# Pacing the Pool engine's indirect DMA issues against the attention logits loop in the three GAT layers

A Trainium2 kernel in raw Bass, reviewed for correctness before it was run.

## The reference

~~~python
import numpy as np
import jax
import jax.numpy as jnp
def _softmax(x, axis=-1):
    return jax.nn.softmax(x, axis=axis)
def _gelu(x):
    return jax.nn.gelu(x, approximate=True)
def _silu(x):
    return jax.nn.silu(x)
def _sigmoid(x):
    return jax.nn.sigmoid(x)
def _layernorm(x, axis=-1, eps=1e-05):
    m = jnp.mean(x, axis=axis, keepdims=True)
    v = jnp.var(x, axis=axis, keepdims=True)
    return (x - m) / jnp.sqrt(v + eps)
def _scatter_add(tgt, idx, src, axis=0):
    return tgt.at[idx].add(src)
def _segment_sum(src, seg, n):
    return jax.ops.segment_sum(src, seg, n)
kernel_name = 'mk_gnn_preln_d4_gnn_r16_e114c2'
def setup_inputs(seed: int=0):
    np.random.seed(seed)
    _w = jnp.asarray
    def _rec_inputs():
        import jax
        import jax.numpy as jnp
        _gk = jax.random.key(seed)
        x = -0.000202 + 1 * jax.random.normal(jax.random.fold_in(_gk, 1), (6250, 128), jnp.float32)
        src = jax.random.randint(jax.random.fold_in(_gk, 2), (100000,), 0, 6250, jnp.int32)
        dst = jax.random.randint(jax.random.fold_in(_gk, 3), (100000,), 0, 6250, jnp.int32)
        _o = jnp.argsort(dst, stable=True)
        src = src[_o]
        dst = dst[_o]
        edge_attr_128 = jax.random.uniform(jax.random.fold_in(_gk, 13), (100000, 128), jnp.float32, 0.0, 1)
        edge_attr_3 = 0.000669165 + 0.999965 * jax.random.normal(jax.random.fold_in(_gk, 14), (100000, 3), jnp.float32)
        edge_weight = jax.random.uniform(jax.random.fold_in(_gk, 16), (100000,), jnp.float32, 0.0, 4.99999)
        return (x, src, dst, edge_attr_128, edge_attr_3, edge_weight)
    x, src, dst, edge_attr_128, edge_attr_3, edge_weight = _rec_inputs()
    def _L0_gnn_setup():
        import jax, jax.numpy as jnp
        import numpy as np
        N_NODES = 3125
        IN_DIM = 128
        OUT_DIM = 128
        N_EDGES = 50000
        key = jax.random.key(seed)
        k_x, k_e, k_ws, k_wn = jax.random.split(key, 4)
        x = jax.random.normal(k_x, (N_NODES, IN_DIM), dtype=jnp.float32)
        edge_index = jax.random.randint(k_e, (2, N_EDGES), 0, N_NODES, dtype=jnp.int64)
        lim = 1.0 / np.sqrt(IN_DIM)
        W_self = jax.random.uniform(k_ws, (OUT_DIM, IN_DIM), jnp.float32, -lim, lim)
        W_neigh = jax.random.uniform(k_wn, (OUT_DIM, IN_DIM), jnp.float32, -lim, lim)
        bias = jnp.zeros((OUT_DIM,), jnp.float32)
        return {'x': x, 'edge_index': edge_index, 'W_self': W_self, 'W_neigh': W_neigh, 'bias': bias}
    _L0_gnn_all = _L0_gnn_setup()
    _L0_gnn_in = {k: v for k, v in _L0_gnn_all.items() if k in ('W_self', 'W_neigh', 'bias')}
    del _L0_gnn_all
    def _L1_gnn_setup():
        import jax, jax.numpy as jnp
        import numpy as np
        IN_FEATS = 128
        OUT_FEATS = 128
        N_NODES = 1250
        N_EDGES = 40000
        R_MIN, R_MAX = (0.0, 5.0)
        LN2 = 0.6931471805599453
        def ssp(x):
            return jax.nn.softplus(x) - LN2
        key = jax.random.key(seed)
        ks = jax.random.split(key, 12)
        h = jax.random.normal(ks[0], (N_NODES, IN_FEATS), dtype=jnp.float32)
        edge_feat = jax.random.uniform(ks[1], (N_EDGES, IN_FEATS), dtype=jnp.float32)
        dist = jax.random.uniform(ks[2], (N_EDGES,), dtype=jnp.float32) * R_MAX
        src = jax.random.randint(ks[3], (N_EDGES,), 0, N_NODES)
        dst = jax.random.randint(ks[4], (N_EDGES,), 0, N_NODES)
        s = 0.1
        W1 = jax.random.normal(ks[5], (IN_FEATS, IN_FEATS), dtype=jnp.float32) * s
        b1 = jnp.zeros((IN_FEATS,), dtype=jnp.float32)
        W2 = jax.random.normal(ks[6], (IN_FEATS, IN_FEATS), dtype=jnp.float32) * s
        b2 = jnp.zeros((IN_FEATS,), dtype=jnp.float32)
        W3 = jax.random.normal(ks[7], (IN_FEATS, OUT_FEATS), dtype=jnp.float32) * s
        b3 = jnp.zeros((OUT_FEATS,), dtype=jnp.float32)
        return {'h': h, 'edge_feat': edge_feat, 'dist': dist, 'src': src, 'dst': dst, 'W1': W1, 'b1': b1, 'W2': W2, 'b2': b2, 'W3': W3, 'b3': b3}
    _L1_gnn_all = _L1_gnn_setup()
    _L1_gnn_in = {k: v for k, v in _L1_gnn_all.items() if k in ('W1', 'b1', 'W2', 'b2', 'W3', 'b3')}
    del _L1_gnn_all
    def _L2_gnn_setup():
        import jax, jax.numpy as jnp
        import numpy as np
        N_NODES = 6250
        N_EDGES = 100000
        D = 128
        N_LAYERS = 3
        def _sage_layer(x, src, dst, Wl, Wr, bias, n_nodes):
            msg_sum = jax.ops.segment_sum(x[src], dst, num_segments=n_nodes)
            cnt = jax.ops.segment_sum(jnp.ones((src.shape[0], 1), x.dtype), dst, num_segments=n_nodes)
            mean = msg_sum / jnp.maximum(cnt, 1.0)
            return mean @ Wl + x @ Wr + bias
        key = jax.random.key(seed)
        k1, k2, k3, k4, k5 = jax.random.split(key, 5)
        scale = 1.0 / np.sqrt(D)
        x = jax.random.normal(k1, (N_NODES, D), dtype=jnp.float32)
        edge_index = jax.random.randint(k2, (2, N_EDGES), 0, N_NODES, dtype=jnp.int64)
        W_agg = jax.random.normal(k3, (N_LAYERS, D, D), dtype=jnp.float32) * scale
        W_root = jax.random.normal(k4, (N_LAYERS, D, D), dtype=jnp.float32) * scale
        b = jax.random.normal(k5, (N_LAYERS, D), dtype=jnp.float32) * scale
        return {'x': x, 'edge_index': edge_index, 'W_agg': W_agg, 'W_root': W_root, 'b': b}
    _L2_gnn_all = _L2_gnn_setup()
    _L2_gnn_in = {k: v for k, v in _L2_gnn_all.items() if k in ('W_agg', 'W_root', 'b')}
    del _L2_gnn_all
    def _L3_gnn_setup():
        import jax, jax.numpy as jnp
        import numpy as np
        N, E, IN, H, ED = (3125, 50000, 128, 128, 3)
        EPS = 1e-05
        def _gat_conv(x, src, dst, ea, W, a_src, a_dst, We, a_edge, bias):
            n = x.shape[0]
            loops = jnp.arange(n, dtype=src.dtype)
            s = jnp.concatenate([src, loops])
            d = jnp.concatenate([dst, loops])
            ea_full = jnp.concatenate([ea, jnp.broadcast_to(ea.mean(0), (n, ea.shape[1]))], 0)
            h = x @ W
            al_s = h @ a_src
            al_d = h @ a_dst
            al_e = ea_full @ We @ a_edge
            alpha = jax.nn.leaky_relu(al_s[s] + al_d[d] + al_e, 0.2)
            amax = jax.ops.segment_max(alpha, d, num_segments=n)
            ex = jnp.exp(alpha - amax[d])
            denom = jax.ops.segment_sum(ex, d, num_segments=n)
            coef = ex / (denom[d] + 1e-16)
            out = jax.ops.segment_sum(h[s] * coef[:, None], d, num_segments=n)
            return out + bias
        def _bn(x, gamma, beta):
            mu = x.mean(0)
            var = ((x - mu) ** 2).mean(0)
            return (x - mu) * jax.lax.rsqrt(var + EPS) * gamma + beta
        key = jax.random.key(seed)
        ks = jax.random.split(key, 40)
        inp = {'x': jax.random.normal(ks[0], (N, IN), jnp.float32), 'edge_index': jax.random.randint(ks[1], (2, E), 0, N, dtype=jnp.int32), 'batch': jnp.zeros((N,), jnp.int32), 'edge_attr': jax.random.normal(ks[2], (E, ED), jnp.float32)}
        i = 3
        for l, cin in ((1, IN), (2, H), (3, H)):
            s = 1.0 / np.sqrt(cin)
            inp[f'W{l}'] = jax.random.normal(ks[i], (cin, H), jnp.float32) * s
            i += 1
            inp[f'as{l}'] = jax.random.normal(ks[i], (H,), jnp.float32) * 0.1
            i += 1
            inp[f'ad{l}'] = jax.random.normal(ks[i], (H,), jnp.float32) * 0.1
            i += 1
            inp[f'We{l}'] = jax.random.normal(ks[i], (ED, H), jnp.float32) * 0.5
            i += 1
            inp[f'ae{l}'] = jax.random.normal(ks[i], (H,), jnp.float32) * 0.1
            i += 1
            inp[f'b{l}'] = jnp.zeros((H,), jnp.float32)
            inp[f'g{l}'] = jnp.ones((H,), jnp.float32)
            inp[f'be{l}'] = jnp.zeros((H,), jnp.float32)
        return inp
    _L3_gnn_all = _L3_gnn_setup()
    _L3_gnn_in = {k: v for k, v in _L3_gnn_all.items() if k in ('W1', 'as1', 'ad1', 'We1', 'ae1', 'b1', 'g1', 'be1', 'W2', 'as2', 'ad2', 'We2', 'ae2', 'b2', 'g2', 'be2', 'W3', 'as3', 'ad3', 'We3', 'ae3', 'b3', 'g3', 'be3')}
    del _L3_gnn_all
    return {'x': x, 'src': src, 'dst': dst, 'edge_attr_128': edge_attr_128, 'edge_attr_3': edge_attr_3, 'edge_weight': edge_weight, 'L0_gnn_W_self': _L0_gnn_in['W_self'], 'L0_gnn_W_neigh': _L0_gnn_in['W_neigh'], 'L0_gnn_bias': _L0_gnn_in['bias'], 'L1_gnn_W1': _L1_gnn_in['W1'], 'L1_gnn_b1': _L1_gnn_in['b1'], 'L1_gnn_W2': _L1_gnn_in['W2'], 'L1_gnn_b2': _L1_gnn_in['b2'], 'L1_gnn_W3': _L1_gnn_in['W3'], 'L1_gnn_b3': _L1_gnn_in['b3'], 'L2_gnn_W_agg': _L2_gnn_in['W_agg'], 'L2_gnn_W_root': _L2_gnn_in['W_root'], 'L2_gnn_b': _L2_gnn_in['b'], 'L3_gnn_W1': _L3_gnn_in['W1'], 'L3_gnn_as1': _L3_gnn_in['as1'], 'L3_gnn_ad1': _L3_gnn_in['ad1'], 'L3_gnn_We1': _L3_gnn_in['We1'], 'L3_gnn_ae1': _L3_gnn_in['ae1'], 'L3_gnn_b1': _L3_gnn_in['b1'], 'L3_gnn_g1': _L3_gnn_in['g1'], 'L3_gnn_be1': _L3_gnn_in['be1'], 'L3_gnn_W2': _L3_gnn_in['W2'], 'L3_gnn_as2': _L3_gnn_in['as2'], 'L3_gnn_ad2': _L3_gnn_in['ad2'], 'L3_gnn_We2': _L3_gnn_in['We2'], 'L3_gnn_ae2': _L3_gnn_in['ae2'], 'L3_gnn_b2': _L3_gnn_in['b2'], 'L3_gnn_g2': _L3_gnn_in['g2'], 'L3_gnn_be2': _L3_gnn_in['be2'], 'L3_gnn_W3': _L3_gnn_in['W3'], 'L3_gnn_as3': _L3_gnn_in['as3'], 'L3_gnn_ad3': _L3_gnn_in['ad3'], 'L3_gnn_We3': _L3_gnn_in['We3'], 'L3_gnn_ae3': _L3_gnn_in['ae3'], 'L3_gnn_b3': _L3_gnn_in['b3'], 'L3_gnn_g3': _L3_gnn_in['g3'], 'L3_gnn_be3': _L3_gnn_in['be3']}
def reference(x, src, dst, edge_attr_128, edge_attr_3, edge_weight, L0_gnn_W_self, L0_gnn_W_neigh, L0_gnn_bias, L1_gnn_W1, L1_gnn_b1, L1_gnn_W2, L1_gnn_b2, L1_gnn_W3, L1_gnn_b3, L2_gnn_W_agg, L2_gnn_W_root, L2_gnn_b, L3_gnn_W1, L3_gnn_as1, L3_gnn_ad1, L3_gnn_We1, L3_gnn_ae1, L3_gnn_b1, L3_gnn_g1, L3_gnn_be1, L3_gnn_W2, L3_gnn_as2, L3_gnn_ad2, L3_gnn_We2, L3_gnn_ae2, L3_gnn_b2, L3_gnn_g2, L3_gnn_be2, L3_gnn_W3, L3_gnn_as3, L3_gnn_ad3, L3_gnn_We3, L3_gnn_ae3, L3_gnn_b3, L3_gnn_g3, L3_gnn_be3):
    import jax
    import jax.numpy as jnp
    def _L0_gnn_ref(x, edge_index, W_self, W_neigh, bias):
        import jax, jax.numpy as jnp
        import numpy as np
        N_NODES = 3125
        IN_DIM = 128
        OUT_DIM = 128
        N_EDGES = 50000
        n_nodes = x.shape[0]
        src, dst = (edge_index[0], edge_index[1])
        agg = jax.ops.segment_sum(x[src], dst, num_segments=n_nodes)
        count = jax.ops.segment_sum(jnp.ones((src.shape[0],), x.dtype), dst, num_segments=n_nodes)
        agg = agg / jnp.maximum(count, 1.0)[:, None]
        h = x @ W_self.T + agg @ W_neigh.T + bias
        return jax.nn.relu(h)
    def _L1_gnn_ref(h, edge_feat, dist, src, dst, W1, b1, W2, b2, W3, b3):
        import jax, jax.numpy as jnp
        import numpy as np
        IN_FEATS = 128
        OUT_FEATS = 128
        N_NODES = 1250
        N_EDGES = 40000
        R_MIN, R_MAX = (0.0, 5.0)
        LN2 = 0.6931471805599453
        def ssp(x):
            return jax.nn.softplus(x) - LN2
        n_nodes = h.shape[0]
        centers = jnp.linspace(R_MIN, R_MAX, IN_FEATS, dtype=jnp.float32)
        delta = (R_MAX - R_MIN) / (IN_FEATS - 1)
        coeff = -0.5 / (delta * delta)
        bf = jnp.exp(coeff * (dist[:, None] - centers[None, :]) ** 2)
        bf = ssp(bf @ W1 + b1)
        bf = ssp(bf @ W2 + b2)
        cut = jnp.where(dist < R_MAX, 0.5 * (jnp.cos(jnp.pi * dist / R_MAX) + 1.0), 0.0)
        msg = h[src] * edge_feat * bf * cut[:, None]
        agg = jax.ops.segment_prod(msg, dst, num_segments=n_nodes)
        out = ssp(agg @ W3 + b3)
        return out
    def _L2_gnn_ref(x, edge_index, W_agg, W_root, b):
        import jax, jax.numpy as jnp
        import numpy as np
        N_NODES = 6250
        N_EDGES = 100000
        D = 128
        N_LAYERS = 3
        def _sage_layer(x, src, dst, Wl, Wr, bias, n_nodes):
            msg_sum = jax.ops.segment_sum(x[src], dst, num_segments=n_nodes)
            cnt = jax.ops.segment_sum(jnp.ones((src.shape[0], 1), x.dtype), dst, num_segments=n_nodes)
            mean = msg_sum / jnp.maximum(cnt, 1.0)
            return mean @ Wl + x @ Wr + bias
        src, dst = (edge_index[0], edge_index[1])
        n = x.shape[0]
        for i in range(N_LAYERS - 1):
            x = _sage_layer(x, src, dst, W_agg[i], W_root[i], b[i], n)
            x = jax.nn.relu(x)
        x = _sage_layer(x, src, dst, W_agg[-1], W_root[-1], b[-1], n)
        return x
    def _L3_gnn_ref(x, edge_index, batch, edge_attr, W1, as1, ad1, We1, ae1, b1, g1, be1, W2, as2, ad2, We2, ae2, b2, g2, be2, W3, as3, ad3, We3, ae3, b3, g3, be3):
        import jax, jax.numpy as jnp
        import numpy as np
        N, E, IN, H, ED = (3125, 50000, 128, 128, 3)
        EPS = 1e-05
        def _gat_conv(x, src, dst, ea, W, a_src, a_dst, We, a_edge, bias):
            n = x.shape[0]
            loops = jnp.arange(n, dtype=src.dtype)
            s = jnp.concatenate([src, loops])
            d = jnp.concatenate([dst, loops])
            ea_full = jnp.concatenate([ea, jnp.broadcast_to(ea.mean(0), (n, ea.shape[1]))], 0)
            h = x @ W
            al_s = h @ a_src
            al_d = h @ a_dst
            al_e = ea_full @ We @ a_edge
            alpha = jax.nn.leaky_relu(al_s[s] + al_d[d] + al_e, 0.2)
            amax = jax.ops.segment_max(alpha, d, num_segments=n)
            ex = jnp.exp(alpha - amax[d])
            denom = jax.ops.segment_sum(ex, d, num_segments=n)
            coef = ex / (denom[d] + 1e-16)
            out = jax.ops.segment_sum(h[s] * coef[:, None], d, num_segments=n)
            return out + bias
        def _bn(x, gamma, beta):
            mu = x.mean(0)
            var = ((x - mu) ** 2).mean(0)
            return (x - mu) * jax.lax.rsqrt(var + EPS) * gamma + beta
        src, dst = (edge_index[0], edge_index[1])
        h = _gat_conv(x, src, dst, edge_attr, W1, as1, ad1, We1, ae1, b1)
        h = _bn(jax.nn.leaky_relu(h, 0.01), g1, be1)
        h = _gat_conv(h, src, dst, edge_attr, W2, as2, ad2, We2, ae2, b2)
        h = _bn(jax.nn.leaky_relu(h, 0.01), g2, be2)
        h = _gat_conv(h, src, dst, edge_attr, W3, as3, ad3, We3, ae3, b3)
        h = _bn(jax.nn.leaky_relu(h, 0.01), g3, be3)
        return h
    edge_index = jnp.stack([src, dst])
    batch0 = jnp.zeros((6250,), jnp.int32)
    h = jnp.maximum(_layernorm(x, axis=-1), 0.0)
    x = x + _L0_gnn_ref(h, edge_index, L0_gnn_W_self, L0_gnn_W_neigh, L0_gnn_bias)
    h = jnp.maximum(_layernorm(x, axis=-1), 0.0)
    x = x + _L1_gnn_ref(h, edge_attr_128, edge_weight, src, dst, L1_gnn_W1, L1_gnn_b1, L1_gnn_W2, L1_gnn_b2, L1_gnn_W3, L1_gnn_b3)
    h = jnp.maximum(_layernorm(x, axis=-1), 0.0)
    x = x + _L2_gnn_ref(h, edge_index, L2_gnn_W_agg, L2_gnn_W_root, L2_gnn_b)
    h = jnp.maximum(_layernorm(x, axis=-1), 0.0)
    x = x + _L3_gnn_ref(h, edge_index, batch0, edge_attr_3, L3_gnn_W1, L3_gnn_as1, L3_gnn_ad1, L3_gnn_We1, L3_gnn_ae1, L3_gnn_b1, L3_gnn_g1, L3_gnn_be1, L3_gnn_W2, L3_gnn_as2, L3_gnn_ad2, L3_gnn_We2, L3_gnn_ae2, L3_gnn_b2, L3_gnn_g2, L3_gnn_be2, L3_gnn_W3, L3_gnn_as3, L3_gnn_ad3, L3_gnn_We3, L3_gnn_ae3, L3_gnn_b3, L3_gnn_g3, L3_gnn_be3)
    return x
_drawn_inputs = setup_inputs
def setup_inputs(seed=0):
    import zlib
    import numpy as np
    out = dict(_drawn_inputs(seed))
    spreads = {'L0_gnn_bias': (0.0, 0.1),
     'L1_gnn_b1': (0.0, 0.8),
     'L1_gnn_b2': (0.0, 0.8),
     'L1_gnn_b3': (0.0, 0.1),
     'L3_gnn_b1': (0.0, 0.1),
     'L3_gnn_g1': (1.0, 0.2),
     'L3_gnn_be1': (0.0, 0.1),
     'L3_gnn_b2': (0.0, 0.1),
     'L3_gnn_g2': (1.0, 0.2),
     'L3_gnn_be2': (0.0, 0.1),
     'L3_gnn_b3': (0.0, 0.1),
     'L3_gnn_g3': (1.0, 0.2),
     'L3_gnn_be3': (0.0, 0.1)}
    factors = {'edge_attr_128': 8.0,
     'edge_weight': 8.0,
     'L1_gnn_W1': 8.0,
     'L1_gnn_W2': 8.0,
     'L1_gnn_W3': 8.0}
    for name, (base, spread) in spreads.items():
        noise = np.random.default_rng([zlib.crc32(name.encode()), seed]).standard_normal(out[name].shape)
        drawn = base * np.exp(spread * noise) if base else spread * noise
        out[name] = jnp.asarray(drawn.astype(out[name].dtype))
    for name, factor in factors.items():
        out[name] = (out[name] * factor).astype(out[name].dtype)
    return out
~~~

## The kernel before

This version passed the check below.

Parts that the change does not touch are left out, as marked.

~~~python
from contextlib import ExitStack
import numpy as np
import concourse.bass as bass
from concourse import mybir
ALU = mybir.AluOpType
ACT = mybir.ActivationFunctionType
F32 = mybir.dt.float32
I32 = mybir.dt.int32
BF16 = mybir.dt.bfloat16
I16 = mybir.dt.int16
U16 = mybir.dt.uint16
AX = mybir.AxisListType
P = 128
N, E, D = 6250, 100000, 128
NT = -(-N // P)
NPAD = NT * P
NLAST = N - (NT - 1) * P
CH = 4
NCH = -(-NT // CH)
CW = CH * D
WA = D + 2
PAIRS = -(-NCH // 2)
ET = 784
EPAD = ET * P
HT = 8
BT = 2 * HT
ITERS = ET // BT
BE = BT * P
HE = HT * P
BODY_HALVES = 2 * ITERS
TB = 112
NB = ET // TB
ACCW = 6400
SROWS = E - (P - 1) * ET
BIGPOS = float(1 << 20)
HUGE = 1.0e30
LN2 = 0.6931471805599453
R_MAX = 5.0
DELTA = R_MAX / (D - 1)
COEFF = -0.5 / (DELTA * DELTA)
EPS = 1e-5
MAGIC = 12582912.0
K = 8
NG = ET // HT
RT = -(-E // P)
LT = RT - (NG - 1) * HT
LH = 4
SG = 34
FG = NG - SG
GROUP_WORDS = HT * D
STAGE_AFTER = {5: (4, 7, 9, 11), 6: (-1, 2, 4, 6, 9, 11), 7: (-1, 2, 4, 6, 9, 11)}
SCATTER_AFTER = 8
GATHER_LAST_AT = NG - 6
COUNT_FROM = 16
FACTS_AT = COUNT_FROM + NG // 2
PERM_FROM = FACTS_AT + 4
PERM_BLOCKS = 4
PERMS = -(-NT // PERM_BLOCKS)
LATE = PERM_FROM + PERMS + 2
PW = 512
PIECES = EPAD // PW
DIST_SLOTS = 3
SAGE = (0, 2, 3, 4)
DENSE = (3, 4)
GAT = (5, 6, 7)
GATHERED = (0, 1, 2, 5, 6, 7)
WN = 8
MASKW = NT * WN
WINDOWS = ET
STEPS = ET + WINDOWS - 1
SLABW = 64
SLABS = WINDOWS * WN // SLABW
SLAB_WORDS = NT * SLABW
LOAD_REGS = 8
BANKS = 4
FIRST_BANK = 3
PLAN_FROM = 2
STEP_FROM = 9
LEAD = 6
FIRST_KEY = 44
TILES_TURNED = 4
TILES_COPIED = 3
RING = 8
UNIT_TILES = 7
UNITS = NT // UNIT_TILES
UNIT_WORDS = CW * UNIT_TILES
SLOTS = 4
PLANS = -(-(STEPS + 1) // PW)
ALL_PLANS = PLANS + -(-WINDOWS // PW)
AHEAD = 4
def build(nc, a, out):
    ds = bass.ds
    with ExitStack() as ctx:
        def sb(name, shape, dt=F32):
            return ctx.enter_context(nc.sbuf_tensor(name, shape, dt))
        def sem(name):
            return ctx.enter_context(nc.semaphore(name))
        def sems(name, n):
            return [sem(f"{name}{i}") for i in range(n)]
        def dram(name, shape, dt=F32):
            return nc.dram_tensor(name, shape, dt, kind="Internal").ap()
        table = [dram("table0", (NPAD, D)), dram("table1", (NPAD, D))]
        perm_rows = dram("perm_rows", (P, NT * D))
        flat_bf = dram("flat_bf", (7, EPAD), BF16)
        soft_rows = dram("soft_rows", (P, EPAD))
        prod_rows = dram("prod_rows", (EPAD, D))
        at_first = dram("at_first", (EPAD, 2))
        at_last = dram("at_last", (EPAD, 2))
        staged = dram("staged", (P, SG * GROUP_WORDS))
        al_flat = dram("al_flat", (EPAD,))
        ex_flat = dram("ex_flat", (EPAD,))
        dst_tiles = dram("dst_tiles", (P, ET), I32)
        adjacency = dram("adjacency", (P, SLABS * SLAB_WORDS))
        X = sb("X", [P, NT * D])
        H = sb("H", [P, ACCW])
        GT = sb("GT", [P, 2 * NT * D])
        G, T = GT[:, 0:NT * D], GT[:, NT * D:2 * NT * D]
        acc = sb("acc", [P, ACCW])
        RO = sb("RO", [P, 2 * BT, D])
        rows, onehot = RO[:, 0:BT, :], RO[:, BT:2 * BT, :]
        iota_coli = sb("iota_coli", [P, 1], I32)
        src_t = sb("src_t", [P, ET], I32)
        srchi_t = sb("srchi_t", [P, ET])
        loc_t = sb("loc_t", [P, ET])
        als_bf = sb("als_bf", [P, 3 * NT], BF16)
        shared = sb("shared", [P, 2 * ET + 2 * PW])
        ex_t, als_t = shared[:, 0:ET], shared[:, ET:2 * ET]
        same_s = sb("same_s", [P, ET])
        last_s = sb("last_s", [P, ET])
        seg0_row = sb("seg0_row", [1, ET], I32)
        vecs = sb("vecs", [P, 20 * D])
        mats = sb("mats", [P, 14 * D])
        iota_row = sb("iota_row", [P, D])
        iota_col = sb("iota_col", [P, 1])
        iota_int = sb("iota_int", [P, D], I32)
        ident = sb("ident", [P, P])
        before = sb("before", [P, P])
        ones = sb("ones", [P, P])
        ones_bf = sb("ones_bf", [3, P], BF16)
        pick_keep = sb("pick_keep", [6, P], BF16)
        pick_start = sb("pick_start", [6, P], BF16)
        affine = sb("affine", [P, 6])
        mid = sb("mid", [P, 2 * CW])
        moments = sb("moments", [P, CH * 6])
        norm = sb("norm", [P, 2 * NT])
        bn = sb("bn", [P, 6 * D])
        plocal = sb("plocal", [P, NT])
        count = sb("count", [P, NT])
        rank0_row = sb("rank0_row", [1, NT], I32)
        firstpos = sb("firstpos", [P, NT], I32)
        lastpos = sb("lastpos", [P, NT], I32)
        rcount = sb("rcount", [P, NT])
        small = sb("small", [P, 8 * NT])
        nd = sb("nd", [P, NT * 2])
        cols = sb("cols", [P, 64])
        edge_cols = sb("edge_cols", [P, 2], I32)
        carry_cols = sb("carry_cols", [P, 2])
        work = sb("work", [P, PW])
        carry_row = work[0:1, 0:4 * P]
        carry_in = sb("carry_in", [P, 1])
        bias_cols = sb("bias_cols", [P, 4])
        PS = ctx.enter_context(nc.psum_tensor("PS", [P, 8 * 512], F32))
        iota_ps = PS[:, 8 * 512 - D:8 * 512]
        def bank(b, w=512):
            return PS[:, b * 512:b * 512 + w]
        X3 = X[:].rearrange("p (t f) -> p t f", f=D)
        G3 = G.rearrange("p (t f) -> p t f", f=D)
        T3 = T.rearrange("p (t f) -> p t f", f=D)
        H3 = H[:, 0:NT * D].rearrange("p (t f) -> p t f", f=D)
        acc3 = acc[:, 0:NT * D].rearrange("p (t f) -> p t f", f=D)
        stage = onehot.rearrange("p a b -> p (a b)")
        def tiles_of(c):
            return range(c * CH, min(NT, (c + 1) * CH))
        def width(c):
            return len(tiles_of(c)) * D
        def chunk(buf3, c):
            return buf3[:, c * CH:c * CH + len(tiles_of(c)), :]
        def flat(buf, c):
            return buf[:, c * CW:c * CW + width(c)]
        def per_node(cols, c):
            n = len(tiles_of(c))
            return cols[:, c * CH:c * CH + n].unsqueeze(2).broadcast_to([P, n, D])
        def as_tiles(ap):
            return ap.rearrange("p (t f) -> p t f", f=D)
        def by_rank(c):
            return PS[:, c % 2 * 512:c % 2 * 512 + width(c)]
        def by_rank_stage(c):
            return stage[:, c % 2 * CW:c % 2 * CW + width(c)]
        def by_node(c):
            return PS[:, (2 + c % 2) * 512:(2 + c % 2) * 512 + width(c)]
        chunk_moments = bn[:, 0:6 * NCH]
        fold_cols = bn[:, 6 * NCH:6 * NCH + 8]
        mean_col, var_col, scale_col, shift_col, as_shift, ad_shift = (fold_cols[:, i:i + 1] for i in range(6))
        scale_wide, shift_wide = bn[:, 2 * D:3 * D], bn[:, 3 * D:4 * D]
        shifted_ps, shifted_a_ps = PS[:, 1536:1536 + D], PS[:, 1536 + D:1536 + D + 2]
        scale_row_ps, shift_row_ps = PS[:, 1536:1536 + D], PS[:, 1536 + D:1536 + 2 * D]
        bias_ps, own_weight_ps = PS[:, 3072:3072 + D], PS[:, 3072 + D:3072 + D + NT]
        def stat_at(c):
            at = 2560 + c % 2 * 512
            return PS[:, at:at + width(c)]
        def nodes_in(c):
            return min(N - c * CH * P, width(c))
        def turned_at(k, c):
            if k == 2:
                at = 1536
            else:
                at = 2048 if k in SAGE else 2560 + c % 2 * 512
            return PS[:, at:at + width(c)]
        def product_at(k, c):
            if k == 2:
                at = 2048
            else:
                at = 2560 if k in SAGE else c % 2 * 512
            return PS[:, at:at + width(c)]
        def chunks_beside(c):
            return range(max(0, 2 * c), min(NCH, 2 * c + 2))
        def wide_products(c):
            at = c % 2 * 1024
            return PS[:, at:at + 1024].rearrange("p (b w) -> p b w", b=2)[:, :, 0:2 * WA]\
                .rearrange("p b (j f) -> p b j f", f=WA)
        def mid_at(c):
# ... lines 222 to 258 left out
        VEC = ["L0_gnn_bias", "L1_gnn_b3", "L2_0", "L2_1", "L2_2"]
# ... lines 260 to 264 left out
        MAT = ["ws_raw", "wn_raw", "ws", "wn", "W1", "W2", "W3", "agg0", "agg1", "agg2",
# ... lines 266 to 277 left out
        V = {n: i for i, n in enumerate(VEC)}
        M = {n: i for i, n in enumerate(MAT)}
# ... lines 280 to 329 left out
        HALF_PI, NEGC, ASUM, VV, AMEAN, ALLSAME, NOLAST, PENALL, EPSC = 0, 1, 2, 5, 14, 17, 18, 19, 20
        AMN, EDGE, THIRTY = 22, 25, 40
# ... lines 332 to 376 left out
        def mask_slot(i):
            j = i % (RING // 2)
            if i % RING < RING // 2:
                at = 2 * ET + j * MASKW // 2
                return shared[:, at:at + MASKW // 2].bitcast(BF16)
            return cut_rows[:, j * MASKW:(j + 1) * MASKW]
        def slab(q):
# ... lines 384 to 486 left out
        lo_hot = sems("lo_hot", 2)
        al_rows = sems("al_rows", 2)
        al_done = sems("al_done", 2)
        turn_out = sem("turn_out")
# ... lines 491 to 544 left out
        def gather_signal(g, j):
            return gathered_end if g == NG - 1 and j >= LH else gathered[g % 2]
        def staged_by(l, g):
            return staged_out[g % 2], 16 * (g // 2 + 1 + l * SG // 2)
        def hold(eng):
            eng.nop(nofuse=True)
        def stepper(eng, own):
# ... lines 552 to 556 left out
            return step
        ctx.enter_context(nc.allow_non_contiguous_dma(reason="a few hundred single words at the start"))
        block = ctx.enter_context(nc.Block())
        @block.sync
        def _(sp):
# ... lines 562 to 696 left out
                            sp.wait_ge(nodes_ready, (turn[2] + 1) * NCH)
                            sp.wait_ge(h_chunks, 3 * NCH + 2)
                        elif n == 2:
                            sp.wait_ge(h_chunks, 3 * NCH + 9)
                        elif n >= SLOTS:
                            sp.wait_ge(units_used, n - SLOTS + 1)
                        of = adjacency[:, c * CH * 2 * SLAB_WORDS:(c * CH * 2 + nslabs(c)) * SLAB_WORDS]\
                            .rearrange("p (s h d) -> p s h d", h=NT, d=SLABW)
                        sp.dma_start(slot_of(n)[:, 0:nslabs(c)],
                                     of[:, :, u * UNIT_TILES:(u + 1) * UNIT_TILES, :]).then_inc(units_in[n % SLOTS], 16)
            for k in range(K):
                if k in DENSE:
                    load_units(k)
                    continue
                if k == 2:
                    sp.dma_start(key_t.bitcast(I32), dst_tiles).then_inc(slabs_moved, 16)
                for c in range(NCH):
                    sp.wait_ge(h_chunks, k * NCH + c + 1)
                    store_chunk(k, c, H3)
                    if k == 0 and c == 0:
                        scan_inputs()
                if k in GAT:
                    l = k - 5
                    sp.wait_ge(attr_space, l + 1)
                    edge_words(attr_again, attr_att, attr_words, 3)
                    with sp.Fori(0, ITERS) as i:
                        for h in range(2):
                            sp.wait_ge(lo_bc[h], i + l * ITERS)
                            sp.dma_start(lo_row[:, h * 1024:(h + 1) * 1024], flat_bf[6:7, ds(i * BE + h * 1024, 1024)])\
                                .then_inc(lo_in[h], 16)
                    def take_back(g):
                        sp.wait_ge(*staged_by(l, g))
                        if g >= 2:
                            sp.wait_ge(*multiplied_by(k, step_of[g - 2]))
                        sp.dma_start(back[:, g % 2 * GROUP_WORDS:(g % 2 + 1) * GROUP_WORDS],
                                     staged[:, g * GROUP_WORDS:(g + 1) * GROUP_WORDS]).then_inc(back_in[g % 2], 16)
                    sp.wait_ge(p_copied, (k + 1) * NCH)
                    sp.wait_ge(table_stored, 16 * table_parts[k])
                    for g in range(2):
                        take_back(g)
                    sp.wait_ge(turn_blk, l + 1)
                    sp.dma_start(al_flat.rearrange("(b t c) -> t b c", t=TB, c=P),
                                 turned.rearrange("p (b c) -> p b c", c=P)).then_inc(al_stored, 16)
                    sp.wait_ge(al_stored, 16 * (l + 1))
                    sp.dma_start(Gs[0], al_flat.rearrange("(p j) -> p j", p=P)).then_inc(al_loaded, 16)
                    sp.wait_ge(first_sc, 16 * NT * (l + 1))
                    sp.dma_start(G[:, ET:3 * ET], at_first.rearrange("(p j) c -> p (j c)", p=P)).then_inc(first_ld, 16)
                    sp.wait_ge(exp_out, 2 * l + 1)
                    sp.dma_start(ex_flat.rearrange("(p j) -> p j", p=P), Gs[6]).then_inc(ex_stored, 16)
                    sp.wait_ge(ex_stored, 16 * (l + 1))
                    sp.dma_start(turned.rearrange("p (b c) -> p b c", c=P),
                                 ex_flat.rearrange("(b t c) -> t b c", t=TB, c=P)).then_inc(ex_loaded, 16)
                    sp.wait_ge(last_in, l + 1)
                    sp.dma_start(at_last.rearrange("(p j) c -> p (j c)", p=P), H[:, 0:2 * ET]).then_inc(last_st, 16)
                    for g in range(2, SG // 2):
                        take_back(g)
                    sp.wait_ge(last_fill, l + 1)
                    sp.dma_start(G, perm_rows).then_inc(perm_loaded, 16)
                    for g in range(SG // 2, SG):
                        take_back(g)
                if k == 0:
                    for p in range(DIST_SLOTS):
                        distances(p)
                    neighbour_edges()
                    sp.wait_ge(zeros_ready, 1)
                    sp.dma_start(at_first.rearrange("(p j) c -> p (j c)", p=P), acc[:, 0:2 * ET]).then_inc(zeros_stored, 16)
                    other_inputs()
                    filter_transfers()
                    sp.wait_ge(perm_copied, PERMS)
                    sp.dma_start(perm_rows, G).then_inc(perm_stored, 16)
                if k == 2:
                    store_slabs()
                    sp.dma_start(G, perm_rows).then_inc(perm_loaded, 16)
                if k == 1:
                    sp.wait_ge(perm_stored, 16)
                    sp.wait_ge(flats_stored, 16 * 8)
                    for h in range(2):
                        sp.wait_ge(soft_stored[h], 16 * NG)
                    for h in range(2):
                        first_softs(0, h)
                    for i in range(2):
                        product_transfers(i)
                    with sp.Fori(2, ITERS - 1) as i:
                        product_transfers(i)
                    product_transfers(ITERS - 1)
                    for m in range(BODY_HALVES - 3, BODY_HALVES):
                        store_products(m // 2, m % 2)
            for c in range(NCH):
                sp.wait_ge(out_ready, c + 1)
                last_tile = min((c + 1) * CH, NT - 1)
                if last_tile > c * CH:
                    sp.dma_start(out[c * CH * P:last_tile * P, :].rearrange("(t p) f -> p t f", p=P),
                                 X3[:, c * CH:last_tile, :]).then_inc(out_stored, 16)
            sp.dma_start(out[(NT - 1) * P:N, :], X3[0:NLAST, NT - 1, :]).then_inc(out_stored, 16)
            sp.wait_ge(out_stored, 16 * NCH)
        @block.gpsimd
        def _(pool):
            step = stepper(pool, consts)
            step(pool.iota(iota_int[:], pattern=[[1, D]], base=0, channel_multiplier=0))
            step(pool.iota(iota_coli[:], pattern=[[0, 1]], base=0, channel_multiplier=1))
            step(pool.memset(ones[:], 1.0))
            step(pool.memset(ident[:], 0.0))
            step(pool.affine_select(out=ident[:], in_=ident[:], compare_op=ALU.not_equal, fill=1.0, base=0,
                                    pattern=[[-1, P]], channel_multiplier=1))
            step(pool.affine_select(out=before[:], in_=ones[:], compare_op=ALU.is_gt, fill=0.0, base=0,
                                    pattern=[[1, P]], channel_multiplier=-1))
            def at(idx):
                return bass.IndirectOffsetOnAxis(idx, 0)
            for k in GATHERED:
                pool.wait_ge(table_stored, 16 * table_parts[k])
                def gathers(i, h):
                    if k == 1:
                        wait(pool, msg_ready, i * 2 + h - 1)
                    else:
                        wait(pool, multiplied[h], i + turn[k] * ITERS)
                    g = 2 * i + h
                    for j in range(real_tiles(g)):
                        t = g * HT + j
                        pool.indirect_dma_start(rows[:, h * HT + j, :], None, table[k % 2], at(src_t[:, t:t + 1]))\
                            .then_inc(gather_signal(g, j), 16)
                def scatter_firsts(l):
                    pool.wait_ge(first_in, l + 1)
                    for t in range(NT):
                        pool.indirect_dma_start(at_first, at(firstpos[:, t:t + 1]), nd[:, 2 * t:2 * t + 2], None,
                                                bounds_check=EPAD - 1, oob_is_err=False).then_inc(first_sc, 16)
                def gather_lasts(l):
                    pool.wait_ge(last_st, 16 * (l + 1))
                    pool.wait_ge(last_fill, l + 1)
                    for t in range(NT):
                        pool.indirect_dma_start(nd[:, 2 * t:2 * t + 2], None, at_last, at(lastpos[:, t:t + 1]),
                                                bounds_check=EPAD - 1, oob_is_err=False).then_inc(last_ga, 16)
                def group(l, g):
                    if g == SCATTER_AFTER:
                        scatter_firsts(l)
                    if g == GATHER_LAST_AT:
                        gather_lasts(l)
                    if g < 2:
                        pool.wait_ge(multiplied[g], turn[k] * ITERS)
                    elif g < SG + 2:
                        pool.wait_ge(*staged_by(l, g - 2))
                    else:
                        pool.wait_ge(*multiplied_by(k, step_of[g - 2]))
                    for j in range(real_tiles(g)):
                        t = g * HT + j
                        pool.indirect_dma_start(rows[:, g % 2 * HT + j, :], None, table[k % 2], at(src_t[:, t:t + 1]))\
                            .then_inc(gather_signal(g, j), 16)
                if k == 0:
                    pool.wait_ge(tiles_copied, 1)
                if k in GAT:
                    l = k - 5
                    for g in range(NG):
                        group(l, g)
                else:
                    for i in range(ITERS):
                        for h in range(2):
                            gathers(i, h)
                if k == 1:
                    for h in range(2):
                        pool.wait_ge(prod_stored[h], 16 * ITERS)
                    for t in range(NT):
                        pool.indirect_dma_start(acc[:, t * D:(t + 1) * D], None, prod_rows, at(lastpos[:, t:t + 1]),
                                                bounds_check=EPAD - 1, oob_is_err=False).then_inc(node_rows[t // (2 * CH)], 16)
        @block.scalar
        def _(s):
            step = stepper(s, act)
            def cutoff_angles():
                s.wait_ge(cut_in, 1)
                step(nc.scalar.activation(w0, w0, ACT.Abs))
                nc.scalar.activation(w1, w0, ACT.Sin, bias=col(HALF_PI), scale=-2.0 * np.pi).then_inc(cut_out, 1)
            def copy_turned(k, c):
                s.wait_ge(p_turned, c + 1 + k * NCH)
                wait(s, p_product, c + k * NCH - 1)
                nc.scalar.activation(mid_at(c), turned_at(k, c), ACT.Copy).then_inc(p_copied, 1)
            n_inverse = 0
            def deviation(x, to, by_log=False):
                nonlocal n_inverse
                n_inverse += 1
                s.wait_ge(var_ready, n_inverse)
                if by_log:
                    step(nc.scalar.activation(to, x, ACT.Ln, bias=col(EPSC)))
                    nc.scalar.activation(to, to, ACT.Exp, scale=-0.5).then_inc(inverse_ready, 1)
                else:
                    nc.scalar.activation(to, x, ACT.Sqrt, bias=col(EPSC)).then_inc(inverse_ready, 1)
            def inverse_deviation(k, c):
                w = slice(c * CH, c * CH + len(tiles_of(c)))
                deviation(mean_var[:, w, 1], rstd_n[:, w], k == 2)
            n_norm = 0
            def normalized_rows(k, c):
                nonlocal n_norm
                n_norm += 1
                s.wait_ge(norm_ready, n_norm)
                for t in tiles_of(c):
                    last = nc.scalar.activation(H3[:, t, :], X3[:, t, :], ACT.Relu, bias=shift_n[:, t:t + 1],
                                                scale=rstd_n[:, t:t + 1])
                last.then_inc(h_chunks, 1)
            rank0 = [s.alloc_register(f"rank0_{j}") for j in range(CH)]
            def copy_windows(k, c):
                done = turn[k] * NCH
                n = len(tiles_of(c))
                s.load(rank0[0:n], rank0_row[0:1, c * CH:c * CH + n])
                first = [s.snap(r, min_val=0, max_val=ACCW - D) for r in rank0[0:n]]
                wait(s, ranks_ready, done + c - 1)
                for j in range(n):
                    last = nc.scalar.activation(rows[:, c % 2 * HT + j, :], acc[:, ds(first[j], D)], ACT.Copy)
                last.then_inc(windows_copied, 1)
            def copy_ranks(k):
                done = turn[k] * NCH
                if k == 0:
                    s.wait_ge(facts_done, 1)
                for h in range(2):
                    s.wait_ge(added[h], (turn[k] + 1) * (ITERS * HT))
                copy_windows(k, 0)
                for c in range(NCH):
                    if c + 1 < NCH:
                        copy_windows(k, c + 1)
                    s.wait_ge(ranks_ready, done + c + 1)
                    wait(s, nodes_ready, done + c - 1)
                    nc.scalar.activation(by_rank_stage(c), by_rank(c), ACT.Copy).then_inc(ranks_copied, 1)
                    after_ranks(k, c - 2)
                for c in range(NCH - 2, NCH + 1):
                    after_ranks(k, c)
                if k in GAT:
                    deviation(var_col, scale_col)
            def after_ranks(k, c):
                if k == 0:
                    normalize(k + 1, c)
            def normalize(k, c):
                if 0 <= c < NCH:
                    inverse_deviation(k, c)
                if 1 <= c <= NCH:
                    normalized_rows(k, c - 1)
            done_regs = [s.alloc_register(f"done{j}") for j in range(LOAD_REGS)]
            done_held = [s.alloc_register(f"done_held{j}") for j in range(LOAD_REGS)]
            def evacuations():
                s.wait_ge(tables_ready, 1)
                s.wait_ge(table_stored, 16 * table_parts[2])
                s.wait_ge(evacuated, AHEAD)
                for w in range(WINDOWS):
                    if w % LOAD_REGS == 0:
                        s.load(done_regs, done_row[:, w:w + LOAD_REGS])
                        for held, r in zip(done_held, done_regs):
                            s.reg_alu(held, r, 1, ALU.max)
                        steps_done = [s.snap(r, min_val=1, max_val=STEPS) for r in done_held]
                    if w % WN == 0 and w // WN >= 2:
                        s.wait_ge(slabs_moved, 16 * (w // WN))
                    s.wait_ge(stepped, steps_done[w % LOAD_REGS])
                    at = w % (2 * WN) // WN * SLAB_WORDS + w % WN * WN
                    to = H[:, at:at + SLAB_WORDS].rearrange("p (h d) -> p h d", d=SLABW)[:, :, 0:WN]
                    bank_of = (FIRST_BANK + (w + 1) % BANKS) * 512
                    bank = PS[:, bank_of:bank_of + MASKW]
                    nc.scalar.activation(to, bank.rearrange("p (h d) -> p h d", d=WN), ACT.Copy)
                    nc.scalar.activation(bank, bank, ACT.Copy, scale=0.0).then_inc(evacuated, 1)
            def dense_layer(k):
                done = (k - 3) * NCH
                for c in range(NCH):
                    copy_turned(k, c)
                    s.wait_ge(units_used, (done + c + 1) * UNITS)
                    wait(s, means_ready, done + c - 1)
                    nc.scalar.activation(sums_sb(c), sums_at(c), ACT.Copy).then_inc(sums_copied, 1)
                    if k == 4:
                        normalize(5, c - 1)
                if k == 4:
                    for c in range(NCH - 1, NCH + 1):
                        normalize(5, c)
            def copy_perm(m):
# ... lines 962 to 1076 left out
        def _(pe):
# ... lines 1078 to 1179 left out
            def count_nodes(q):
                h = q % 2
                pe.wait_ge(count_ready[h], q // 2 + 1)
                for j in range(HT):
                    last = mm(counts_ps, lo_digit[:, h, j, :], hi_digit[:, h, j, :], start=(q == 0 and j == 0),
                              stop=(q == NG - 1 and j == HT - 1))
                last.then_inc(counted[h], 1)
            def sum_facts():
# ... lines 1188 to 1201 left out
            def count_tiles(p):
# ... lines 1203 to 1206 left out
                if p < PLANS:
                    pe.wait_ge(tiles_copied, TILES_COPIED + 2)
                    for to, parts in ((key_ps, key_parts), (lo_ps, [lo_part])):
                        for q, part in enumerate(parts):
                            for b in range(NB):
                                last = mm(to[:, 0:plan_width(p)], part[:, b * P:(b + 1) * P],
                                          compared(b)[:, 0:plan_width(p)], start=(q == 0 and b == 0),
                                          stop=(q == len(parts) - 1 and b == NB - 1))
                last.then_inc(edges_counted, 1)
            def turn_rises(n):
# ... lines 1217 to 1247 left out
            def edge_pass(k):
                for c in range(NG):
# ... lines 1250 to 1252 left out
                    for j in range(real_tiles(c)):
                        if j % 4 == 0:
                            windows_free(k, 2 * c + j // 4)
                        if c == NG - 1 and j == LH:
                            last.then_inc(multiplied_first, 1)
                            pe.wait_ge(*end_gathered_by(k))
# ... lines 1259 to 1266 left out
                    elif 1 <= c <= NCH:
                        multiply_rows(k, c - 1)
                    if k == 0 and c < NCH:
                        turn_rows(k, c)
                    if k == 0:
# ... lines 1272 to 1291 left out
            def dense_pass(k):
                done = (k - 3) * NCH
                of = dense_in_rows(k)
                def add_units(c, units):
                    for u in units:
                        n = (done + c) * UNITS + u
                        pe.wait_ge(units_in[n % SLOTS], 16 * (n // SLOTS + 3))
                        for j in range(UNIT_TILES):
                            t = u * UNIT_TILES + j
                            if c == 0 and (j == 0 or t % CH == 0):
                                pe.wait_ge(h_chunks, k * NCH + t // CH + 1)
                            last = mm(sums_at(c).rearrange("p (s d) -> p s d", d=SLABW), of[:, t, :],
# ... lines 1304 to 1322 left out
            def weighted_pass(k):
                for c in range(NG):
# ... lines 1325 to 1334 left out
                    for j in range(real_tiles(c)):
                        if c == NG - 1 and j == LH:
                            last.then_inc(multiplied_first, 1)
                            pe.wait_ge(*end_gathered_by(k))
# ... lines 1339 to 1376 left out
            def carries(n):
                nonlocal n_carry
                for _ in range(n):
                    n_carry += 1
# ... lines 1381 to 1385 left out
            def attention(l):
# ... lines 1387 to 1392 left out
                def candidates(i, h):
                    pe.wait_ge(lo_hot[h], i + 1 + l * ITERS)
                    pe.wait_ge(al_done[h], i + l * ITERS)
                    for j in range(HT):
                        o = (4 + h) * 512 + j * NT
                        for part in range(3):
                            last = mm(PS[:, o:o + NT], hot_bf[:, h, j, :], als_bf[:, part * NT:(part + 1) * NT],
                                      start=(part == 0), stop=(part == 2))
                    last.then_inc(al_rows[h], 1)
                pe.wait_ge(first_in, l + 1)
                for h in range(2):
# ... lines 1404 to 1446 left out
        def _(v):
# ... lines 1448 to 1619 left out
            def inverse_taken():
                nonlocal n_inverse
                n_inverse += 1
                v.wait_ge(inverse_ready, n_inverse)
# ... lines 1624 to 1658 left out
            def add_group(k, c, t, between=None):
# ... lines 1660 to 1668 left out
                for j in range(n):
                    if c == NG - 1 and j == LH:
                        v.wait_ge(*multiplied_by(k, c))
                    if j == 0:
                        wait(v, added[1 - h], (i + h) * HT + before_pass)
                    else:
                        v.wait_ge(added[h], i * HT + j + before_pass)
                    at = acc[:, ds(first[j], D)]
                    tt(at, at, window_at(k, c, j), ALU.add).then_inc(added[h], 1 if j < n - 1 else HT - n + 1)
                    if between:
                        between(j)
            def edge_pass(k):
# ... lines 1681 to 1685 left out
                for c in range(NG):
                    if k == 0 and c > 0:
                        for p in pieces_of(c - 1):
                            first_softplus(p)
# ... lines 1690 to 1796 left out
            def gather_and_build():
                made = 0
                def masks_to(n):
                    nonlocal made
                    while made < min(n, STEPS):
                        mask_step(made)
# ... lines 1803 to 1901 left out
            def messages(i, h):
                if real(i):
                    v.wait_ge(attr_in[h], (i + 1) * 16 + (16 if isinstance(i, int) and i == ITERS - 1 and h else 0))
                    if isinstance(i, int) and 2 * i + h == NG - 1:
                        v.wait_ge(*gathered_by(1, NG - 1))
                        v.wait_ge(*end_gathered_by(1))
# ... lines 1908 to 1965 left out
            def mean_layer(k):
# ... lines 1967 to 1969 left out
                for c in range(NCH):
# ... lines 1971 to 1976 left out
                    else:
                        ts(g, g, 0.0, None, ALU.max).then_inc(h_chunks, 1)
                    if k == 0 and c > 1:
                        shift_rows(c - 2, False)
                if k == 0:
# ... lines 1982 to 1997 left out
            def linked_scan(dst, d0, d1, ops, whole, start, backward=False):
                nonlocal n_carry
                n_carry += 1
                r = (lambda x: x[:, ::-1]) if backward else (lambda x: x)
# ... lines 2002 to 2017 left out
            def attention(k):
# ... lines 2019 to 2037 left out
                def make_lo(i, h):
                    v.wait_ge(lo_bc[h], i + 1 + l * ITERS)
                    v.wait_ge(al_rows[h], i + l * ITERS)
                    hold(v)
                    ts(hot_bf[:, h, :, :].rearrange("p a b -> p (a b)"), PS[:, h * 1024:(h + 1) * 1024], iota_col[:],
                       None, ALU.is_equal).then_inc(lo_hot[h], 1)
                def pick(i, h):
                    at = l * ITERS + i
                    mask = Hs[h][:, 0:HT * NT].rearrange("p (t c) -> p t c", c=NT)
                    cand = PS[:, (4 + h) * 512:(4 + h) * 512 + HT * NT].rearrange("p (t c) -> p t c", c=NT)
                    v.wait_ge(al_done[h], at)
                    v.wait_ge(al_rows[h], at + 1)
                    hold(v)
                    for j in range(HT):
# ... lines 2052 to 2182 left out
CONSTS = 6
FIRST_LOADS = 5
SCAN_LOADS = 3 * 3 + 2
LOADS = 13 + 6 + 8 + 3 + 1 + 3 + 6
_NAMES = ["x", "src", "dst", "edge_attr_128", "edge_attr_3", "edge_weight", "L0_gnn_W_self", "L0_gnn_W_neigh",
# ... lines 2188 to 2190 left out
def kernel(**inputs):
# ... lines 2192 to 2195 left out
    for name in _NAMES:
        x = np.ascontiguousarray(inputs[name])
        arrays[f"in_{name}"] = x
        aps[name] = nc.dram_tensor(f"in_{name}", x.shape, mybir.dt.from_np(x.dtype), kind="ExternalInput").ap()
    out = nc.dram_tensor("out_x", (N, D), F32, kind="ExternalOutput").ap()
# ... lines 2201 to 2204 left out
~~~

## The change

In the GAT layers the Pool queue issues hundreds of row gathers and first-edge scatters while the logits of the attention are being computed. The change spreads these issues over the logits iterations: every seven issues count as one iteration, and the Pool engine may run about three iterations ahead of `al_rows[1]`, which the PE raises once per iteration. The first 28 issues of a layer go out freely, and the pacing stops when the 49 iterations have been covered.

~~~diff
--- before.py
+++ after.py
@@ -76,8 +76,10 @@
 FIRST_BANK = 3
 PLAN_FROM = 2
 STEP_FROM = 9
 LEAD = 6
+ISSUES_PER_LOGITS = 7
+LOGITS_BEHIND = 3
 FIRST_KEY = 44
 TILES_TURNED = 4
 TILES_COPIED = 3
 RING = 8
@@ -813,11 +815,19 @@
                     for j in range(real_tiles(g)):
                         t = g * HT + j
                         pool.indirect_dma_start(rows[:, h * HT + j, :], None, table[k % 2], at(src_t[:, t:t + 1]))\
                             .then_inc(gather_signal(g, j), 16)
+                issued = 0
+                def in_step_with_logits(l):
+                    nonlocal issued
+                    i, at = divmod(issued, ISSUES_PER_LOGITS)
+                    issued += 1
+                    if at == 0 and LOGITS_BEHIND < i < ITERS:
+                        pool.wait_ge(al_rows[1], i - LOGITS_BEHIND + l * ITERS)
                 def scatter_firsts(l):
                     pool.wait_ge(first_in, l + 1)
                     for t in range(NT):
+                        in_step_with_logits(l)
                         pool.indirect_dma_start(at_first, at(firstpos[:, t:t + 1]), nd[:, 2 * t:2 * t + 2], None,
                                                 bounds_check=EPAD - 1, oob_is_err=False).then_inc(first_sc, 16)
                 def gather_lasts(l):
                     pool.wait_ge(last_st, 16 * (l + 1))
@@ -837,8 +847,9 @@
                     else:
                         pool.wait_ge(*multiplied_by(k, step_of[g - 2]))
                     for j in range(real_tiles(g)):
                         t = g * HT + j
+                        in_step_with_logits(l)
                         pool.indirect_dma_start(rows[:, g % 2 * HT + j, :], None, table[k % 2], at(src_t[:, t:t + 1]))\
                             .then_inc(gather_signal(g, j), 16)
                 if k == 0:
                     pool.wait_ge(tiles_copied, 1)
~~~

## The check

The check is the build for the chip, then a run in the instruction-level simulator with its race detector on. The run must end, and the outputs must be finite and agree with the reference within bounds. The ways it can end:

A. it passes
B. a data race: two accesses to the same memory (SBUF, PSUM or DRAM) that nothing orders, a PSUM bank conflict among them
C. a semaphore race: a wait that different increments can meet, or an increment or clear that is not ordered with a wait and can change what the wait sees
D. deadlock or hang: instructions wait on each other for ever, whether the build finds the cycle, the simulator stops, or the run times out
E. NaN or inf turns up in an output or on the way
F. wrong values: finite, but they differ from the reference by more than the check allows
G. a read of memory that was never written or still holds another tile's data, or an access out of bounds
H. the build refuses the kernel: no space, an operand or instruction that the hardware rules do not allow, or a check of the builder such as low-precision accumulation
I. the chip stops the program with an error

## The review, before the run

The change adds only waits on Pool. It cannot remove an ordering, so the main question is whether every new wait can be met.

**Python and builder.** `issued` is bound in the Pool function, reset for every `k`, and reached with `nonlocal`. The thresholds are plain integers. Safe.

**Counts on `al_rows[1]`.** The visible producer is the PE, in `candidates(i, 1)`: `last.then_inc(al_rows[h], 1)`, once per iteration. That gives 49 per layer, so layer `l` ends at 49(l+1). The new wait asks for `i - LOGITS_BEHIND + l * ITERS` with i from 4 to 48, so 1 to 45 above 49l. No threshold exceeds what is produced. One engine increments in order and nothing shown clears the semaphore, so there is no semaphore race.

**Memory.** Gathers into `rows`, scatters into `at_first` and gathers into `nd` keep their old waits (`staged_by`, `multiplied_by`, `first_in`, `last_st`). Addresses, shapes and numerics are unchanged.

**Tail of the pacing.** The last paced issue is 336, which needs 45 of 49 iterations. The scatters are issues 64 to 112. SP waits for `first_sc` only after the logits have been stored and reloaded, so that end looks safe.

**Start of the pacing.** This deserves the least trust. Issue 28 is group 3, j = 4, since 3·8 + 4 = 28. There i = 4, and Pool waits for `al_rows[1]` to reach 1 + 49l. So group 3 cannot finish gathering until `candidates(0, 1)` of the same layer has run.

`candidates` comes after `pe.wait_ge(first_in, l + 1)`. It multiplies by `als_bf`, which holds the attention terms of all 49 node tiles. These come from the layer's projection, so all 13 chunks must have been turned, copied by `copy_turned` and multiplied. The copy is Scalar work: `nc.scalar.activation(mid_at(c), turned_at(k, c), ACT.Copy).then_inc(p_copied, 1)`.

Groups 0 to 33 are also staged out to DRAM. The SP program for GAT layers shows only `take_back`, and the Pool program issues no staging stores. That leaves the Scalar queue, whose part is left out. `STAGE_AFTER = {5: (4, 7, 9, 11), 6: (-1, 2, 4, 6, 9, 11), ...}` reads as chunk numbers of the projection loop (-1 to 12) after which one group is staged.

`SCATTER_AFTER = 8` supports this reading. Six staged groups plus two halves of `rows` make eight groups that can be gathered before `first_in`.

On that reading, k = 5 gives this cycle:
- Scalar, after chunk 11, waits for all of group 3 to be gathered before storing it. `copy_turned(5, 12)` is behind that wait.
- Pool has issued 28 gathers and waits for `al_rows[1] >= 1`.
- PE cannot reach `candidates(0, 1)` without `first_in`, hence without chunk 12.
- The vector engine waits for that chunk's product.

If Scalar runs one chunk ahead and escapes in k = 5, k = 6 stages group 3 after chunk 6, with several chunks still uncopied. Groups 4 and 5, due after chunks 9 and 11, would also need `al_rows[1]` at 51 and 52 (issues 35 and 42). Before the change these groups needed only the table and the earlier staging, so there was no cycle.

Staging in the projection needs 32 free issues for k = 5 and 48 for k = 6 and 7. The code allows 28. Only a staging order in the omitted Scalar code that differs from this reading would save it.

Chances: A 0.12, B 0.01, C 0.01, D 0.83, E 0.005, F 0.01, G 0.005, H 0.01, I 0.00.

Forecast: D

## The result

The version deadlocked.

~~~text
DeadlockException: Deadlock detected!
simulate(): machine quiescent with 7 timeline(s) still parked — deadlock:
  core 0 I-110337: parked on SemWait { wait: SyncWait { sync_type: semaphore, id: 210, ant_name: Some("lo_bc0"), wait_mode: sem_ge_reg, wait_value: None, wait_reg: Some("SP_SP___fori_1844_i_snap_1847") }, receive_overhead_ns: 0 }
  core 0 I-26978: parked on SemWait { wait: SyncWait { sync_type: semaphore, id: 139, ant_name: Some("gathered1"), wait_mode: sem_ge_imm, wait_value: Some(18880), wait_reg: None }, receive_overhead_ns: 4 }
  core 0 I-61041: parked on SemWait { wait: SyncWait { sync_type: semaphore, id: 135, ant_name: Some("p_copied"), wait_mode: sem_ge_imm, wait_value: Some(78), wait_reg: None }, receive_overhead_ns: 12 }
  core 0 I-86703: parked on SemWait { wait: SyncWait { sync_type: semaphore, id: 136, ant_name: Some("p_product"), wait_mode: sem_ge_imm, wait_value: Some(78), wait_reg: None }, receive_overhead_ns: 7 }
  core 0 I-86704: parked on DeviceAcquire { device: Engine { engine: DVE, component: WAIT_STAGE }, role: OTHER, parts: DeviceParts { mask: 65535, mode: 0 } }
  core 0 I-86706: parked on DeviceAcquire { device: Engine { engine: DVE, component: WAIT_STAGE }, role: OTHER, parts: DeviceParts { mask: 65535, mode: 0 } }
  core 0 I-9934: parked on SemWait { wait: SyncWait { sync_type: semaphore, id: 215, ant_name: Some("al_rows1"), wait_mode: sem_ge_imm, wait_value: Some(1), wait_reg: None }, receive_overhead_ns: 8 }
  Core 0: PE waits for ACT, ACT waits for PL, PL waits for PE.
  The program has branches, so an instruction said to be still to come may never run.
  Core 0: PE is stuck at I-61041 (EventSemaphore, just before kernel.py:1133): p_copied (Sem135) is 77 and must be >= 78. ACT I-26981 (Activation, kernel.py:880) would add 1, but comes 2 instructions after I-26978, where ACT is stuck; 26 more instructions would add to it.
  Core 0: ACT is stuck at I-26978 (DMACopy, kernel.py:1029): gathered1 (Sem139) is 18816 and must be >= 18880. PL I-9935 (DMACopy, kernel.py:852) would add 16, but comes 1 instruction after I-9934, where PL is stuck; 1151 more instructions would add to it.
  Core 0: PL is stuck at I-9934 (RegisterMove, just before kernel.py:852): al_rows1 (Sem215) is 0 and must be >= 1. PE I-61118 (Matmult, kernel.py:1410) would add 1, but comes 64 instructions after I-61041, where PE is stuck; 5 more instructions would add to it.
[cut]
~~~

## The repair

A later version passed the same check. Against the failing version:

~~~diff
--- before.py
+++ after.py
@@ -72,19 +72,19 @@
 SLABS = WINDOWS * WN // SLABW
 SLAB_WORDS = NT * SLABW
 LOAD_REGS = 8
 BANKS = 4
 FIRST_BANK = 3
 PLAN_FROM = 2
 STEP_FROM = 9
 LEAD = 6
 ISSUES_PER_LOGITS = 7
-LOGITS_BEHIND = 3
+LOGITS_BEHIND = 8
 FIRST_KEY = 44
 TILES_TURNED = 4
 TILES_COPIED = 3
 RING = 8
 UNIT_TILES = 7
 UNITS = NT // UNIT_TILES
 UNIT_WORDS = CW * UNIT_TILES
 SLOTS = 4
 PLANS = -(-(STEPS + 1) // PW)
~~~

## Why

**The fault.** `in_step_with_logits` makes Pool wait for the logits loop before issues that an earlier phase still needs. The lines are `LOGITS_BEHIND = 3`, `if at == 0 and LOGITS_BEHIND < i < ITERS:` and the wait on `al_rows[1]` under it. The first paced issue has i = 4, which is issue 28, so 28 issues go out freely. Group 3 covers issues 24 to 31, so the wait stands between its fourth and fifth tile.

**Code order on each engine, layer k = 5 (l = 0).**
- Pool: four gathers of group 3, then the wait for `al_rows[1] >= 1`, then the other four.
- Scalar: the copy of chunk 11, then a DMA that needs all of group 3, then the copy of chunk 12. `STAGE_AFTER = {5: (4, 7, 9, 11), ...}` gives the fourth staged group to chunk 11.
- PE: the wait for the copy of chunk 12, and 64 instructions later the matmul of `candidates` that raises `al_rows1`.

**The counts agree.** NCH is 13, so `p_copied` reaches 6 · 13 = 78 only after the last chunk of k = 5. At 77, chunk 11 is copied and chunk 12 is not.

For `gathered1`, a full pass has 49 odd groups. The last one, g = 97, has six real tiles, of which two signal `gathered_end`. That is (48 · 8 + 4) · 16 = 6208 per pass. Passes 0, 1 and 2 give 18624, group 1 of k = 5 gives 18752, and all of group 3 gives 18880. Scalar waits for 18880 and the value is 18816, which is 64 short, or four gathers of 16. Those are issues 28 to 31.

**The cycle.** PE, at `p_copied >= 78`, waits for Scalar. Scalar, at `gathered1 >= 18880`, waits for Pool. Pool, at `al_rows1 >= 1`, waits for PE. Each holder's increment comes after its own stuck instruction, so no timing can break it. The Vector wait on `p_product >= 78` and the SP wait on `lo_bc0` are not in the cycle the tool names. They wait for work that stands beyond it.

**The repair.** The only changed line is `LOGITS_BEHIND = 8`. The first paced issue now has i = 9, which is issue 63, and it asks for `al_rows[1]` to reach 1 + 49l. The staging inside the projection needs groups 0 to 3 in k = 5 (32 issues) and, by the six entries of `STAGE_AFTER`, groups 0 to 5 in k = 6 and 7 (48 issues). With 63 free issues, none of these groups meets the pacing.

This removes the edge from Pool to PE for the whole projection. It is a cure and not a silenced check. The largest threshold falls from 45 to 40 of the 49 increments per layer. `ISSUES_PER_LOGITS` and the counting of scatters are unchanged. The scatters begin at issue 64, so they played no part; the free count of 28 is the product 7 · 4 of both constants.

**Not settled.** By the count above, 7 · (LOGITS_BEHIND + 1) must be at least 48 for the projection, so 6 would give 49. That value was not run. Staging during the logits loop is in lines left out, so whether it asks for more is open. The failing run stopped in k = 5; k = 6 and 7 with the value 3 were not run.

## On a chip

It would hang on a chip too, because the three waits form a cycle by program order alone. The Trainium skill's "Debugging Trainium Hangs" names an unsatisfiable set of semaphore waits as a usual cause of a hang, and by that page the run would end in `NRT_TIMEOUT` or status 1204. This version was not run on a chip.

## The review in hindsight

The review was right, down to the loop trip. The step that decided it was turning the pacing constant into an issue number and then into a group: "Issue 28 is group 3, j = 4, since 3·8 + 4 = 28." It then asked who needs group 3 before `candidates(0, 1)` can run, and read `STAGE_AFTER` as chunk numbers after which Scalar stages one group. The run confirms that reading: Scalar stands at group 3 with chunk 11 copied and chunk 12 not.

The cross-check through `SCATTER_AFTER = 8` was useful, since six staged groups plus two halves of `rows` give the eight groups gathered before `first_in`.

Its path from PE to chunk 12 was longer than the one the tool names. It went through `first_in` and the vector engine, while PE is already held by its own wait on `p_copied` before it reaches `candidates`; that wait is in lines left out, so the review could not see it. The cycle and the letter are the same either way.

Its numbers for what must go free, 32 issues for k = 5 and 48 for k = 6 and 7, also fit the repair, which frees 63.

## What to carry to other kernels

A change that only adds waits takes away no ordering between accesses, but it can close a cycle. For every new throttle, compute the first operation it holds back and list everything that consumes that operation's result. If a consumer stands, in its own engine's program order, before work that the awaited raise of the throttle's semaphore depends on, directly or through other engines, the kernel hangs. A threshold below the total count of increments does not show that the wait can be met; the first wait has to be checked against the phase before.
